# A change to a kernel

A Trainium2 kernel in raw Bass. Each change is traced through the code before it is run; then its result is given, and at the end why.

## The inputs

The reference program's inputs, by name, type and shape:

~~~text
r_bottom_mlp_out: float32 [2048, 128]
ids: int32 [2048, 27]
tbl_0: float32 [1000, 128]
tbl_1: float32 [12500, 128]
tbl_2: float32 [1000, 128]
tbl_3: float32 [1000, 128]
tbl_4: float32 [125000, 128]
tbl_5: float32 [1000, 128]
tbl_6: float32 [1250, 128]
tbl_7: float32 [1250, 128]
tbl_8: float32 [1000, 128]
tbl_9: float32 [1250, 128]
tbl_10: float32 [1000, 128]
tbl_11: float32 [12500, 128]
tbl_12: float32 [1000, 128]
tbl_13: float32 [12500, 128]
tbl_14: float32 [1000, 128]
tbl_15: float32 [1250, 128]
tbl_16: float32 [1250, 128]
tbl_17: float32 [1000, 128]
tbl_18: float32 [1000, 128]
tbl_19: float32 [12500, 128]
tbl_20: float32 [1250, 128]
tbl_21: float32 [1250, 128]
tbl_22: float32 [1250, 128]
tbl_23: float32 [12500, 128]
tbl_24: float32 [1000, 128]
tbl_25: float32 [1250, 128]
tbl_26: float32 [1000, 128]
W_top1: float32 [607, 512]
b_top1: float32 [512]
W_top2: float32 [512, 256]
b_top2: float32 [256]
W_top3: float32 [256, 1]
~~~

## The kernel

This version passes the check below.

~~~python
import concourse.bass as bass
from concourse import mybir
from contextlib import ExitStack
BATCH, FEATURES, D = 2048, 27, 128
SMALL_VOCAB = 1000
ONEHOT_TABLES = 8
BLOCK, HALF, TILE = 512, 256, 128
BLOCKS, TILES = BATCH // BLOCK, BLOCK // TILE
PAD = 32
GROUP = 4
JG = BLOCK // GROUP
PG = FEATURES - 1
PAIRS = FEATURES * PG // 2
CHUNK = PAIRS // 3
H1, H2 = 512, 256
HIGH, LOW = 0, 1
def slots(vocabs):
    onehot = [f for f in range(FEATURES) if vocabs[f] == SMALL_VOCAB][:ONEHOT_TABLES]
    gathered = [f for f in range(FEATURES) if f not in onehot]
    return gathered, onehot
def pair_rows(order):
    rows = []
    for g in range(PG):
        for f in range(g + 1, FEATURES):
            a, b = max(order[f], order[g]), min(order[f], order[g])
            rows.append(D + a * (a - 1) // 2 + b)
    return rows
def dlrm_tower(nc, bottom, ids, ids_onehot, tables, w_bottom_a, w_pairs, w_bottom_b, b1, w2, b2, w3, out):
    fp32, fp32r, i32 = mybir.dt.float32, mybir.dt.float32r, mybir.dt.int32
    ALU = mybir.AluOpType
    ACT = mybir.ActivationFunctionType
    gathered, onehot = slots([t.shape[0] for t in tables])
    NG, NO = len(gathered), len(onehot)
    VB = 8
    VP = SMALL_VOCAB // VB
    VP_A = VP // 16 * 16
    FQ = 4
    TQ = (NG + FQ - 1) // FQ
    RAWS = 5
    OP = NO // 2
    assert NO % 2 == 0 and VP <= 128
    def hot_use(half, p):
        return [("hot", half, p)]
    def tile_use(t):
        return [("tile", t, u) for u in range(TQ)]
    BUILD_ORDER = (hot_use(0, 0) + hot_use(0, 1) + tile_use(0) + hot_use(0, 2) + hot_use(0, 3) + tile_use(1)
                   + tile_use(2)[0:2] + hot_use(1, 0) + tile_use(2)[2:3] + hot_use(1, 1) + tile_use(2)[3:4]
                   + hot_use(1, 2) + tile_use(2)[4:5] + hot_use(1, 3) + tile_use(3))
    BUILDS = len(BUILD_ORDER)
    assert OP == 4 and TQ == 5 and BUILDS % 2 == 0
    def bank_slots(u):
        return range(u * FQ, min((u + 1) * FQ, NG))
    def nth(*use):
        return BUILD_ORDER.index(use)
    def tile_end(t):
        return nth("tile", t, TQ - 1) + 1
    def hot_end(half, p):
        return nth("hot", half, p) + 1
    HOTS = 2 * 2 * NO
    GB = 8
    GU = TILE // GROUP // GB
    GRAMS = TILES * GU
    GC = GROUP * PG
    RB = 4
    RG = (PG + RB - 1) // RB
    M1, M2 = H1 // 128, H2 // 128
    USE_R, USE_G, USE_X = 0, 1, 1 + RG
    USE_1 = USE_X + 3
    USE_2 = USE_1 + M1
    USE_Y = USE_2 + M2
    DENSE = USE_Y + 1
    reader = ["dve"] + ["dve" if u % 2 == 0 else "act" for u in range(RG)] + ["dve"] * 3 + ["dve"] * M1 + ["act"] * M2 + ["act"]
    HIGHS = 1 + 3 + M1
    assert DENSE % 2 == 0 and len(reader) == DENSE
    def read_by(engine, upto):
        return reader[:upto].count(engine)
    ctx = ExitStack()
    with ctx:
        def sb(name, shape, dt):
            return ctx.enter_context(nc.sbuf_tensor(name, shape, dt))
        def sem(name):
            return ctx.enter_context(nc.semaphore(name))
        KIB = 1024
        arena_at = (nc.sbuf_base + 31) // 32 * 32
        arena = sb("arena", [128, 20 * KIB // 4], fp32)
        weight_arena_at = (nc.sbuf_base + 31) // 32 * 32
        weight_arena = sb("weight_arena", [128, 12 * KIB // 4], fp32)
        def in_arena(name, shape, dt, at):
            return nc.alloc_sbuf_tensor_at(name, shape, dt, offset=arena_at + at)
        def in_weight_arena(name, shape, dt, at):
            return nc.alloc_sbuf_tensor_at(name, shape, dt, offset=weight_arena_at + at)
        raw = in_arena("raw", [128, RAWS, VB * D], fp32, 0)
        w1p_raw = in_weight_arena("w1p_raw", [CHUNK, 3, H1], fp32, 0)
        w1b_raw = in_weight_arena("w1b_raw", [128, H1], fp32, 6 * KIB)
        w2_raw = in_weight_arena("w2_raw", [128, M1, H2], fp32, 8 * KIB)
        pairT = in_weight_arena("pairT", [CHUNK, 2, 3, BLOCK], fp32r, 0)
        gram = in_arena("gram", [128, PG, JG], fp32, 0)
        h1 = in_arena("h1", [128, 2, M1, BLOCK], fp32r, 0)
        h2 = in_arena("h2", [128, M2, BLOCK], fp32, 16 * KIB)
        embT = sb("embT", [128, HALF, PAD], fp32)
        rows = sb("rows", [128, 2, NG * D], fp32)
        idx = sb("idx", [128, TILES, FEATURES], i32)
        table = sb("table", [128, NO, 2, VB * D], fp32r)
        id_raw = sb("id_raw", [128, 2, 2, HALF], i32)
        hot = sb("hot", [128, 2, 2, VB // 2, HALF], fp32r)
        vocab_i = sb("vocab_i", [128, VB], i32)
        vocab = sb("vocab", [128, VB], fp32)
        ident = sb("ident", [128, 128], fp32)
        packed = sb("packed", [128, GROUP, PAIRS], fp32)
        w1b_more = packed[:, 0:2, 0:H1 // 2]
        bot = sb("bot", [128, GROUP, D], fp32)
        botT = sb("botT", [128, 2, BLOCK], fp32r)
        w1p = sb("w1p", [CHUNK, 2, 3, H1], fp32r)
        w1b = sb("w1b", [128, 2, H1], fp32r)
        w2s = sb("w2s", [128, 2, M1, H2], fp32r)
        w3s = sb("w3s", [128, M2], fp32)
        b1s = sb("b1s", [128, M1], fp32)
        b2s = sb("b2s", [128, M2], fp32)
        y = sb("y", [128, GROUP], fp32)
        ps_build = [ctx.enter_context(nc.psum_tensor(f"ps_build{i}", [128, 512], fp32)) for i in range(2)]
        ps_gram = [ctx.enter_context(nc.psum_tensor(f"ps_gram{i}", [128, 1024], fp32)) for i in range(2)]
        ps_dense = [ctx.enter_context(nc.psum_tensor(f"ps_dense{i}", [128, 512], fp32)) for i in range(2)]
        consts_made = sem("consts_made")
        weights_in = sem("weights_in")
        idx_in = [sem(f"idx_in{t}") for t in range(TILES)]
        rows_in = [[sem(f"rows_in{s}_{u}") for u in range(TQ)] for s in range(2)]
        raw_in = [sem(f"raw_in{s}") for s in range(RAWS)]
        id_in = [sem(f"id_in{s}") for s in range(2)]
        bot_in = sem("bot_in")
        pad_set = sem("pad_set")
        table_high = sem("table_high")
        table_low = sem("table_low")
        w1b_added = sem("w1b_added")
        weights_high = sem("weights_high")
        weights_low = sem("weights_low")
        loads_begun = sem("loads_begun")
        gathers_begun = sem("gathers_begun")
        hot_made = sem("hot_made")
        hot_used = sem("hot_used")
        built = sem("built")
        emb_done = sem("emb_done")
        grammed = sem("grammed")
        gram_dve = sem("gram_dve")
        gram_act = sem("gram_act")
        densed = sem("densed")
        relu_done = sem("relu_done")
        high_made = sem("high_made")
        dense_dve = sem("dense_dve")
        dense_act = sem("dense_act")
        dve_step = sem("dve_step")
        out_done = sem("out_done")
        dense_read = {"dve": dense_dve, "act": dense_act}
        WEIGHT_LOADS = 7
        FIRST_STEPS = [(0, (0, 1), 0), (1, (0,), 1), (1, (1,), 2), (2, (0,), 3), (2, (1,), 4), (3, (0, 1), None)]
        def second_steps(half):
            return [(u, (0, 1), u - 1 if half == 0 and u in (1, 2) else None) for u in range(GU)]
        def gram_pieces(t, u, k):
            src = ps_gram[u % 2][PAD * k:PAD * (k + 1), :].rearrange("p (h c) -> p h c", h=2)
            src = src[:, :, 0:GB // 2 * GC].rearrange("p h (g c) -> p c h g", g=GB // 2)[:, k * PG:(k + 1) * PG]
            j = (t * GU + u) * GB
            dst = gram[PAD * k:PAD * (k + 1), :, j:j + GB].rearrange("p f (h g) -> p f h g", h=2)
            return dst, src
        def pack_pieces(u):
            for g in range(u * RB, min((u + 1) * RB, PG)):
                n = PG - g
                at = PAIRS - n * (n + 1) // 2
                src = ps_dense[(USE_G + u) % 2][:, (g % RB) * 128:(g % RB + 1) * 128]
                yield packed[:, :, at:at + n], src.rearrange("p (k f) -> p k f", k=GROUP)[:, :, g + 1:FEATURES]
        block = ctx.enter_context(nc.Block())
        @block.sync
        def _(sp):
            def load_idx(at, t):
                sp.dma_start(idx[:, t, :], ids[bass.ds(at, BLOCK), :][t * TILE:(t + 1) * TILE, :]).then_inc(idx_in[t], 16)
            def load_ids(at, n):
                half, p = n // OP, n % OP
                src = ids_onehot[2 * p:2 * p + 2, bass.ds(at, BLOCK)][:, half * HALF:(half + 1) * HALF]
                sp.dma_start(id_raw[:, n % 2, :, :], src.unsqueeze(0).broadcast_to([128, 2, HALF])).then_inc(id_in[n % 2], 16)
            def load_bottom(at):
                src = bottom[bass.ds(at, BLOCK), :].rearrange("(j k) d -> j k d", k=GROUP)
                sp.dma_start(bot[:, :, :], src).then_inc(bot_in, 16)
            def load_table(q):
                src = tables[onehot[q]].rearrange("(p v) d -> p (v d)", v=VB)
                sp.dma_start(raw[0:VP_A, q % RAWS, :], src[0:VP_A, :]).then_inc(raw_in[q % RAWS], 16)
                sp.dma_start(raw[VP_A:VP, q % RAWS, :], src[VP_A:VP, :]).then_inc(raw_in[q % RAWS], 16)
            def store(i, at):
                sp.wait_ge(dense_act, read_by("act", DENSE) * (i + 1))
                sp.sem_inc(loads_begun, 1)
                sp.dma_start(out[bass.ds(at, BLOCK), :].rearrange("(j k) o -> j (k o)", k=GROUP), y[:, :]).then_inc(out_done, 16)
            load_idx(0, 0)
            load_ids(0, 0)
            load_table(0)
            load_table(1)
            load_ids(0, 1)
            load_table(2)
            load_table(3)
            load_idx(0, 1)
            load_table(4)
            load_idx(0, 2)
            load_idx(0, 3)
            for q in range(RAWS, NO):
                sp.wait_ge(table_low, q - RAWS + 1)
                load_table(q)
            load_bottom(0)
            for n in range(2, 2 * OP):
                sp.wait_ge(hot_made, 4 * (n - 1))
                load_ids(0, n)
            with sp.Fori(1, BLOCKS) as i:
                at = sp.snap(i * BLOCK)
                before = sp.snap(i * BLOCK - BLOCK)
                def next_idx(t):
                    for u in range(TQ):
                        sp.wait_ge(rows_in[t % 2][u], 16 * len(bank_slots(u)) * (2 * i - 1 + t // 2))
                        sp.sem_inc(loads_begun, 1)
                    load_idx(at, t)
                def next_ids(n):
                    sp.wait_ge(hot_made, HOTS * i + 4 * (n - 1))
                    sp.sem_inc(loads_begun, 1)
                    load_ids(at, n)
                next_idx(0)
                next_idx(1)
                next_idx(2)
                next_ids(0)
                next_ids(1)
                next_idx(3)
                sp.wait_ge(densed, DENSE * (i - 1) + USE_R + 1)
                sp.sem_inc(loads_begun, 1)
                load_bottom(at)
                for n in range(2, OP + 1):
                    next_ids(n)
                store(i - 1, before)
                for n in range(OP + 1, 2 * OP):
                    next_ids(n)
            store(BLOCKS - 1, BATCH - BLOCK)
            sp.wait_ge(out_done, 16 * BLOCKS)
        @block.gpsimd
        def _(pool):
            nc.gpsimd.iota(vocab_i[:, :], pattern=[[1, VB]], base=0, channel_multiplier=VB).then_inc(consts_made, 1)
            nc.gpsimd.memset(ident[:, :], 0.0).then_inc(consts_made, 1)
            pool.wait_ge(consts_made, 2)
            nc.gpsimd.affine_select(out=ident[:, :], in_=ident[:, :], compare_op=ALU.not_equal, fill=1.0, base=0,
                                    pattern=[[-1, 128]], channel_multiplier=1).then_inc(consts_made, 1)
            def gather(i, t):
                pool.wait_ge(idx_in[t], 16 * (i + 1))
                for u in range(TQ):
                    if t >= 2:
                        pool.wait_ge(built, BUILDS * i + nth("tile", t - 2, u) + 1)
                    elif not (isinstance(i, int) and i == 0):
                        pool.wait_ge(built, BUILDS * (i - 1) + nth("tile", t + 2, u) + 1)
                    pool.sem_inc(gathers_begun, 1)
                    for s in bank_slots(u):
                        f = gathered[s]
                        nc.gpsimd.indirect_dma_start(
                            rows[:, t % 2, s * D:(s + 1) * D], None, tables[f],
                            bass.IndirectOffsetOnAxis(idx[:, t, f:f + 1], 0)).then_inc(rows_in[t % 2][u], 16)
            for t in range(TILES):
                gather(0, t)
            with pool.Fori(1, BLOCKS) as i:
                for t in range(TILES):
                    gather(i, t)
        @block.vector
        def _(dve):
            def low_part(dst, whole, high):
                return nc.vector.tensor_tensor(dst, whole, high.bitcast(fp32), ALU.subtract)
            def split_table(q):
                dve.wait_ge(table_high, q + 1)
                low_part(table[0:VP, q, LOW, :], raw[0:VP, q % RAWS, :], table[0:VP, q, HIGH, :]).then_inc(table_low, 1)
            def make_hot(i, half, p, parts=range(4)):
                n = half * OP + p
                first = isinstance(i, int) and i == 0
                if 0 in parts:
                    dve.wait_ge(id_in[n % 2], 16 * (OP * i + n // 2 + 1))
                for part in parts:
                    q, v0 = part // 2, part % 2
                    if n > 0 and part < 3:
                        dve.wait_ge(hot_used, 3 * (2 * OP * i + n - 1) + part + 1)
                    elif n > 0:
                        dve.wait_ge(built, BUILDS * i + hot_end((n - 1) // OP, (n - 1) % OP))
                    elif not first and part < 3:
                        dve.wait_ge(hot_used, 3 * (2 * OP * i - 1) + part + 1)
                    elif not first:
                        dve.wait_ge(built, BUILDS * (i - 1) + hot_end(1, OP - 1))
                    for v in range(VB // 2):
                        row = v0 * VB // 2 + v
                        last = nc.vector.tensor_scalar(hot[0:VP, q, v0, v, :], id_raw[0:VP, n % 2, q, :],
                                                       vocab[0:VP, row:row + 1], None, ALU.is_equal)
                    last.then_inc(hot_made, 1)
            def empty_gram(i, t, u):
                dve.wait_ge(grammed, GRAMS * i + t * GU + u + 1)
                for k in (0, 1):
                    last = nc.vector.tensor_copy(*gram_pieces(t, u, k))
                last.then_inc(gram_dve, 1)
            def pairs_of_half(i, half, next_hot):
                for n in range(2 * GU):
                    empty_gram(i, 2 * half + n // GU, n % GU)
                    if next_hot and n % 2:
                        make_hot(*next_hot, [n // 2])
            def dense_low(i, w, high_n, dst, high, rows_used=128):
                dve.wait_ge(high_made, HIGHS * i + high_n + 1)
                low_part(dst, ps_dense[w % 2][0:rows_used, :], high).then_inc(dense_dve, 1)
            def pack(i, u):
                dve.wait_ge(densed, DENSE * i + USE_G + u + 1)
                for dst, src in pack_pieces(u):
                    last = nc.vector.tensor_copy(dst, src)
                last.then_inc(dense_dve, 1)
            def dense(i, hots):
                dense_low(i, USE_R, 0, botT[:, LOW, :], botT[:, HIGH, :])
                for u in range(0, RG, 2):
                    pack(i, u)
                    hots(1, u // 2)
                for c in range(3):
                    dense_low(i, USE_X + c, 1 + c, pairT[:, LOW, c, :], pairT[:, HIGH, c, :], CHUNK)
                hots(2, 0)
                for m in range(M1):
                    if m < 3:
                        hots(2, m + 1)
                    dense_low(i, USE_1 + m, 4 + m, h1[:, LOW, m, :], h1[:, HIGH, m, :])
            def add_w1b():
                dve.wait_ge(weights_in, 16 * WEIGHT_LOADS)
                halves = w1b_raw[:, :].rearrange("p (a b) -> p a b", a=2)
                nc.vector.tensor_tensor(halves, halves, w1b_more, ALU.add).then_inc(w1b_added, 1)
            def split_weights():
                dve.wait_ge(weights_high, 3)
                low_part(w1p[:, LOW, :, :], w1p_raw[:, :, :], w1p[:, HIGH, :, :]).then_inc(weights_low, 1)
                low_part(w1b[:, LOW, :], w1b_raw[:, :], w1b[:, HIGH, :]).then_inc(weights_low, 1)
                low_part(w2s[:, LOW, :, :], w2_raw[:, :, :], w2s[:, HIGH, :, :]).then_inc(weights_low, 1)
            def block_work(i, more):
                if not (isinstance(i, int) and i == 0):
                    make_hot(i, 0, 3)
                pairs_of_half(i, 0, (i, 1, 0))
                for p in range(1, OP):
                    make_hot(i, 1, p)
                if isinstance(i, int) and i == 0:
                    add_w1b()
                    split_weights()
                pairs_of_half(i, 1, (i + 1, 0, 0) if more else None)
            nc.vector.memset(embT[:, :, FEATURES:PAD], 0.0).then_inc(pad_set, 1)
            dve.wait_ge(consts_made, 1)
            nc.vector.tensor_copy(vocab[:, :], vocab_i[:, :]).then_inc(dve_step, 1)
            dve.wait_ge(dve_step, 1)
            make_hot(0, 0, 0)
            split_table(0)
            split_table(1)
            for p in range(1, OP):
                make_hot(0, 0, p, [0])
                split_table(2 * p)
                make_hot(0, 0, p, [1])
                split_table(2 * p + 1)
                make_hot(0, 0, p, [2, 3])
            block_work(0, True)
            with dve.Fori(1, BLOCKS - 1) as i:
                dense(i - 1, lambda p, part: make_hot(i, 0, p, [part]))
                block_work(i, True)
            dense(BLOCKS - 2, lambda p, part: make_hot(BLOCKS - 1, 0, p, [part]))
            block_work(BLOCKS - 1, False)
            dense(BLOCKS - 1, lambda p, part: None)
        @block.scalar
        def _(act):
            def load_weights():
                for dst, src in ((w1b_raw[:, :], w_bottom_a), (w1b_more, w_bottom_b.rearrange("p (a b) -> p a b", a=2)),
                                 (w1p_raw[:, :, :], w_pairs.rearrange("(c p) h -> p c h", c=3)),
                                 (w2_raw[:, :, :], w2.rearrange("(c p) h -> p c h", p=128)),
                                 (w3s[:, :], w3), (b1s[:, :], b1), (b2s[:, :], b2)):
                    act.dma_start(dst, src).then_inc(weights_in, 16)
            def split_table(q):
                act.wait_ge(raw_in[q % RAWS], 32 * (q // RAWS + 1))
                nc.scalar.copy(table[0:VP, q, HIGH, :], raw[0:VP, q % RAWS, :]).then_inc(table_high, 1)
            def split_weights():
                act.wait_ge(weights_in, 16 * WEIGHT_LOADS)
                nc.scalar.copy(w1p[:, HIGH, :, :], w1p_raw[:, :, :]).then_inc(weights_high, 1)
                nc.scalar.copy(w2s[:, HIGH, :, :], w2_raw[:, :, :]).then_inc(weights_high, 1)
                act.wait_ge(w1b_added, 1)
                nc.scalar.copy(w1b[:, HIGH, :], w1b_raw[:, :]).then_inc(weights_high, 1)
            def emb_hot(i, half, p):
                s = nth("hot", half, p)
                act.wait_ge(built, BUILDS * i + s + 1)
                nc.scalar.copy(embT[:, :, NG + 2 * p:NG + 2 * p + 2],
                               ps_build[s % 2][:, :].rearrange("p (q b) -> p b q", q=2)).then_inc(emb_done, 1)
            def emb_tile(i, t, banks=range(TQ)):
                for u in banks:
                    s = nth("tile", t, u)
                    n = min(FQ, NG - u * FQ)
                    act.wait_ge(built, BUILDS * i + s + 1)
                    src = ps_build[s % 2][:, 0:n * 128].rearrange("p (f b) -> p b f", f=n)
                    b = t % 2 * TILE
                    nc.scalar.copy(embT[:, b:b + TILE, u * FQ:u * FQ + n], src).then_inc(emb_done, 1)
            def empty_gram(i, t, u):
                act.wait_ge(grammed, GRAMS * i + t * GU + u + 1)
                for k in (2, 3):
                    last = nc.scalar.copy(*gram_pieces(t, u, k))
                last.then_inc(gram_act, 1)
            def pairs_of_half(i, half):
                t = 2 * half
                for u, banks, lookups in FIRST_STEPS:
                    if 1 in banks:
                        empty_gram(i, t, u)
                    if lookups is not None:
                        emb_tile(i, t + 1, [lookups])
                for u, banks, lookups in second_steps(half):
                    empty_gram(i, t + 1, u)
                    if lookups is not None:
                        emb_tile(i, t + 2, [lookups])
            def dense_high(i, w, dst, rows_used=128):
                act.wait_ge(densed, DENSE * i + w + 1)
                nc.scalar.copy(dst, ps_dense[w % 2][0:rows_used, :]).then_inc(high_made, 1)
            def relayout(i):
                dense_high(i, USE_R, botT[:, HIGH, :])
                for u in range(RG):
                    if reader[USE_G + u] == "act":
                        act.wait_ge(densed, DENSE * i + USE_G + u + 1)
                        for dst, src in pack_pieces(u):
                            last = nc.scalar.copy(dst, src)
                        last.then_inc(dense_act, 1)
            def pair_highs(i):
                for c in range(3):
                    dense_high(i, USE_X + c, pairT[:, HIGH, c, :], CHUNK)
            def layer1(i, between=None):
                for m in range(M1):
                    if between is not None:
                        emb_tile(between, 0, [m])
                    w = USE_1 + m
                    act.wait_ge(densed, DENSE * i + w + 1)
                    nc.scalar.activation(ps_dense[w % 2][:, :], ps_dense[w % 2][:, :], ACT.Relu,
                                         bias=b1s[:, m:m + 1]).then_inc(relu_done, 1)
                    act.wait_ge(relu_done, M1 * i + m + 1)
                    nc.scalar.copy(h1[:, HIGH, m, :], ps_dense[w % 2][:, :]).then_inc(high_made, 1)
            def layer2(i, m):
                w = USE_2 + m
                act.wait_ge(densed, DENSE * i + w + 1)
                nc.scalar.activation(h2[:, m, :], ps_dense[w % 2][:, :], ACT.Relu,
                                     bias=b2s[:, m:m + 1]).then_inc(dense_act, 1)
            def layer3(i):
                act.wait_ge(densed, DENSE * i + USE_Y + 1)
                nc.scalar.copy(y[:, :], ps_dense[USE_Y % 2][:, 0:GROUP]).then_inc(dense_act, 1)
            def second_half(i):
                emb_hot(i, 1, 0)
                for p in range(1, OP):
                    emb_tile(i, 2, [p + 1])
                    if isinstance(i, int) and p == 2:
                        split_weights()
                    emb_hot(i, 1, p)
                pairs_of_half(i, 1)
            for q in range(NO):
                split_table(q)
                if q == 3:
                    emb_hot(0, 0, 0)
                if q == 5:
                    emb_hot(0, 0, 1)
            load_weights()
            emb_tile(0, 0)
            emb_hot(0, 0, 2)
            emb_hot(0, 0, 3)
            pairs_of_half(0, 0)
            second_half(0)
            with act.Fori(1, BLOCKS) as i:
                relayout(i - 1)
                emb_hot(i, 0, 0)
                pair_highs(i - 1)
                emb_hot(i, 0, 1)
                layer1(i - 1, i)
                emb_tile(i, 0, [4])
                layer2(i - 1, 0)
                emb_hot(i, 0, 2)
                emb_hot(i, 0, 3)
                layer2(i - 1, 1)
                layer3(i - 1)
                pairs_of_half(i, 0)
                second_half(i)
                act.wait_ge(out_done, 16 * i)
            relayout(BLOCKS - 1)
            pair_highs(BLOCKS - 1)
            layer1(BLOCKS - 1)
            layer2(BLOCKS - 1, 0)
            layer2(BLOCKS - 1, 1)
            layer3(BLOCKS - 1)
        @block.tensor
        def _(pe):
            def build_bank(i, s):
                if s >= 2:
                    pe.wait_ge(emb_done, BUILDS * i + s - 1)
                elif not (isinstance(i, int) and i == 0):
                    pe.wait_ge(emb_done, BUILDS * i)
                return ps_build[s % 2]
            def dense_bank(i, w):
                if w >= 2:
                    e = reader[w - 2]
                    pe.wait_ge(dense_read[e], read_by(e, DENSE) * i + read_by(e, w - 1))
                return ps_dense[w % 2]
            def onehot_pair(i, half, p, parts=range(4)):
                n = half * OP + p
                s = nth("hot", half, p)
                bank = build_bank(i, s) if 0 in parts else ps_build[s % 2]
                for part in parts:
                    q, v0 = part // 2, part % 2
                    if isinstance(i, int) and i == 0 and half == 0 and v0 == 0:
                        pe.wait_ge(table_low, 2 * p + q + 1)
                    pe.wait_ge(hot_made, HOTS * i + 4 * n + part + 1)
                    for v in range(VB // 2):
                        row = (v0 * VB // 2 + v) * D
                        for bits in (HIGH, LOW):
                            last = nc.tensor.matmul(bank[:, q * HALF:(q + 1) * HALF],
                                                    table[0:VP, 2 * p + q, bits, row:row + D],
                                                    hot[0:VP, q, v0, v, :], start=(v0 == v == bits == 0),
                                                    stop=(v0 == 1 and v == VB // 2 - 1 and bits == LOW))
                    last.then_inc(hot_used if part < 3 else built, 1)
            def transpose_tile(i, t, banks=range(TQ)):
                for u in banks:
                    pe.wait_ge(rows_in[t % 2][u], 16 * len(bank_slots(u)) * (2 * i + t // 2 + 1))
                    bank = build_bank(i, nth("tile", t, u))
                    for f, s in enumerate(bank_slots(u)):
                        last = nc.tensor.transpose(bank[:, f * 128:(f + 1) * 128], rows[:, t % 2, s * D:(s + 1) * D],
                                                   ident[:, :])
                    last.then_inc(built, 1)
            def pair_products(i, t, u, banks):
                v = t * GU + u
                if 0 in banks:
                    if u == 0:
                        pe.wait_ge(emb_done, BUILDS * i + max(tile_end(t), hot_end(t // 2, OP - 1)))
                    if v >= 2:
                        pe.wait_ge(gram_dve, GRAMS * i + v - 1)
                        pe.wait_ge(gram_act, GRAMS * i + v - 1)
                for b in banks:
                    for g in range(GB // 2):
                        at = t % 2 * TILE + (u * GB + b * GB // 2 + g) * GROUP
                        c = b * 512 + g * GC
                        last = nc.tensor.matmul(ps_gram[u % 2][:, c:c + GC],
                                                embT[:, at:at + GROUP, :].rearrange("p k f -> p (k f)"),
                                                embT[:, at:at + GROUP, 0:PG], start=True, stop=True)
                if 1 in banks:
                    last.then_inc(grammed, 1)
            def bottom_back(i):
                pe.wait_ge(bot_in, 16 * (i + 1))
                bank = dense_bank(i, USE_R)
                for k in range(GROUP):
                    last = nc.tensor.transpose(bank[:, k * JG:(k + 1) * JG], bot[:, k, :], ident[:, :])
                last.then_inc(densed, 1)
            def relayout(i, banks):
                if 0 in banks:
                    pe.wait_ge(gram_dve, GRAMS * (i + 1))
                    pe.wait_ge(gram_act, GRAMS * (i + 1))
                for u in banks:
                    bank = dense_bank(i, USE_G + u)
                    for g in range(u * RB, min((u + 1) * RB, PG)):
                        last = nc.tensor.transpose(bank[:, (g % RB) * 128:(g % RB + 1) * 128], gram[:, g, :], ident[:, :])
                    last.then_inc(densed, 1)
            def wait_dense(i, upto):
                for e in ("dve", "act"):
                    pe.wait_ge(dense_read[e], read_by(e, DENSE) * i + read_by(e, upto))
            def pairs_back(i, chunks):
                if 0 in chunks:
                    wait_dense(i, USE_X)
                for c in chunks:
                    bank = dense_bank(i, USE_X + c)
                    for k in range(GROUP):
                        last = nc.tensor.transpose(bank[0:CHUNK, k * JG:(k + 1) * JG],
                                                   packed[:, k, c * CHUNK:(c + 1) * CHUNK], ident[:, :])
                    last.then_inc(densed, 1)
            def split_product(bank, w, x, first=False, end=False):
                for m, (a, b) in enumerate(((HIGH, HIGH), (HIGH, LOW), (LOW, HIGH))):
                    last = nc.tensor.matmul(bank[:, :], w(a), x(b), start=(first and m == 0), stop=(end and m == 2))
                return last
            def layer1(i, between=None):
                for m in range(M1):
                    if between is not None:
                        transpose_tile(between, 0, [m])
                    bank = dense_bank(i, USE_1 + m)
                    cols = slice(m * 128, (m + 1) * 128)
                    if m == 0:
                        wait_dense(i, USE_G)
                    split_product(bank, lambda a: w1b[:, a, cols], lambda b: botT[:, b, :], first=True)
                    if m == 0:
                        wait_dense(i, USE_1)
                    for c in range(3):
                        last = split_product(bank, lambda a: w1p[:, a, c, cols], lambda b: pairT[:, b, c, :], end=(c == 2))
                    last.then_inc(densed, 1)
            def layer2(i, m, chunks=range(M1)):
                w = USE_2 + m
                bank = dense_bank(i, w) if 0 in chunks else ps_dense[w % 2]
                cols = slice(m * 128, (m + 1) * 128)
                for c in chunks:
                    if m == 0:
                        wait_dense(i, USE_1 + c + 1)
                    last = split_product(bank, lambda a: w2s[:, a, c, cols], lambda b: h1[:, b, c, :],
                                         first=(c == 0), end=(c == M1 - 1))
                if M1 - 1 in chunks:
                    last.then_inc(densed, 1)
            def layer3(i):
                wait_dense(i, USE_Y)
                bank = dense_bank(i, USE_Y)
                for k in range(GROUP):
                    for c in range(M2):
                        last = nc.tensor.matmul(bank[:, k:k + 1], h2[:, c, k * JG:(k + 1) * JG], w3s[:, c:c + 1],
                                                start=(c == 0), stop=(c == M2 - 1))
                last.then_inc(densed, 1)
            def pairs_of_half(i, half):
                t = 2 * half
                for u, banks, lookups in FIRST_STEPS:
                    pair_products(i, t, u, banks)
                    if lookups is not None:
                        transpose_tile(i, t + 1, [lookups])
                for u, banks, lookups in second_steps(half):
                    pair_products(i, t + 1, u, banks)
                    if lookups is not None:
                        transpose_tile(i, t + 2, [lookups])
            def second_half(i):
                onehot_pair(i, 1, 0)
                for p in range(1, OP):
                    transpose_tile(i, 2, [p + 1])
                    onehot_pair(i, 1, p)
                pairs_of_half(i, 1)
            pe.wait_ge(consts_made, 3)
            onehot_pair(0, 0, 0)
            onehot_pair(0, 0, 1)
            transpose_tile(0, 0)
            onehot_pair(0, 0, 2)
            onehot_pair(0, 0, 3)
            pe.wait_ge(pad_set, 1)
            pairs_of_half(0, 0)
            second_half(0)
            pe.wait_ge(weights_low, 3)
            with pe.Fori(1, BLOCKS) as i:
                onehot_pair(i, 0, 0, [0])
                bottom_back(i - 1)
                relayout(i - 1, [0])
                onehot_pair(i, 0, 0, [1])
                relayout(i - 1, [1, 2])
                onehot_pair(i, 0, 0, [2])
                relayout(i - 1, [3, 4])
                onehot_pair(i, 0, 0, [3])
                relayout(i - 1, [5, 6])
                onehot_pair(i, 0, 1, [0])
                pairs_back(i - 1, [0, 1])
                onehot_pair(i, 0, 1, [1])
                pairs_back(i - 1, [2])
                onehot_pair(i, 0, 1, [2, 3])
                layer1(i - 1, i)
                layer2(i - 1, 0, [0, 1, 2])
                transpose_tile(i, 0, [4])
                layer2(i - 1, 0, [3])
                onehot_pair(i, 0, 2)
                onehot_pair(i, 0, 3)
                layer2(i - 1, 1)
                layer3(i - 1)
                pairs_of_half(i, 0)
                second_half(i)
                pe.wait_ge(dense_act, read_by("act", DENSE) * i)
            bottom_back(BLOCKS - 1)
            relayout(BLOCKS - 1, range(RG))
            pairs_back(BLOCKS - 1, range(3))
            layer1(BLOCKS - 1)
            layer2(BLOCKS - 1, 0)
            layer2(BLOCKS - 1, 1)
            layer3(BLOCKS - 1)
def kernel(**inputs):
    import numpy as _np
    import concourse.bacc as _bacc
    from concourse import mybir as _mybir
    from concourse.bass_utils import run_bass_kernel_spmd as _run
    nc = _bacc.Bacc("TRN2", target_bir_lowering=False, num_devices=1)
    tables = [_np.asarray(inputs[f"tbl_{f}"]) for f in range(FEATURES)]
    ids = _np.asarray(inputs["ids"])
    w1 = _np.asarray(inputs["W_top1"])
    gathered, onehot = slots([t.shape[0] for t in tables])
    layouts = {
        "bottom": _np.asarray(inputs["r_bottom_mlp_out"]),
        "ids": ids,
        "ids_onehot": ids[:, onehot].T,
        "w_bottom_a": w1[0:D],
        "w_pairs": w1[pair_rows(gathered + onehot)],
        "w_bottom_b": w1[D + PAIRS:],
        "b1": _np.asarray(inputs["b_top1"]).reshape(H1 // 128, 128).T,
        "w2": _np.asarray(inputs["W_top2"]),
        "b2": _np.asarray(inputs["b_top2"]).reshape(H2 // 128, 128).T,
        "w3": _np.asarray(inputs["W_top3"]).reshape(H2 // 128, 128).T,
    }
    arrays, args = {}, {}
    def operand(name, a):
        a = _np.ascontiguousarray(a)
        arrays[name + "_dram"] = a
        return nc.dram_tensor(name + "_dram", a.shape, _mybir.dt.from_np(a.dtype), kind="ExternalInput").ap()
    for name, a in layouts.items():
        args[name] = operand(name, a)
    args["tables"] = [operand(f"tbl_{f}", t) for f, t in enumerate(tables)]
    args["out"] = nc.dram_tensor("y_dram", (BATCH, 1), _mybir.dt.float32, kind="ExternalOutput").ap()
    dlrm_tower(nc, **args)
    r = _run(nc, [arrays], core_ids=[0])
    return r.results[0]["y_dram"]
~~~

## The check

Each version is built for the chip and then run in the instruction-level simulator with its race detector on. The run must end, and the outputs must be finite and agree with the reference within bounds. A version can fail by a data race, a semaphore race, a deadlock, NaN or inf, wrong values, a read of memory that it has not written, or a refusal by the build. The simulator fills memory that was never written with NaN and refuses most reads of bytes that still belong to an earlier tile.

## Change 1, to the kernel above

~~~diff
--- before.py
+++ after.py
@@ -20,8 +20,8 @@
     return gathered, onehot
 def pair_rows(order):
     rows = []
-    for g in range(PG):
-        for f in range(g + 1, FEATURES):
+    for f in range(1, FEATURES):
+        for g in range(f):
             a, b = max(order[f], order[g]), min(order[f], order[g])
             rows.append(D + a * (a - 1) // 2 + b)
     return rows
@@ -39,15 +39,19 @@
     RAWS = 5
     OP = NO // 2
     assert NO % 2 == 0 and VP <= 128
-    def hot_use(half, p):
-        return [("hot", half, p)]
-    def tile_use(t):
-        return [("tile", t, u) for u in range(TQ)]
-    BUILD_ORDER = (hot_use(0, 0) + hot_use(0, 1) + tile_use(0) + hot_use(0, 2) + hot_use(0, 3) + tile_use(1)
-                   + tile_use(2)[0:2] + hot_use(1, 0) + tile_use(2)[2:3] + hot_use(1, 1) + tile_use(2)[3:4]
-                   + hot_use(1, 2) + tile_use(2)[4:5] + hot_use(1, 3) + tile_use(3))
+    def hot_use(half, p, bank):
+        return [(("hot", half, p), bank)]
+    def tile_use(t, first_bank):
+        return [(("tile", t, u), (first_bank + u) % 2) for u in range(TQ)]
+    first, inner = tile_use(2, 0)[:2], [(use, (1 - b)) for use, b in tile_use(2, 0)[2:]]
+    build_plan = (hot_use(0, 0, 0) + hot_use(0, 1, 1) + tile_use(0, 0) + hot_use(0, 2, 1) + hot_use(0, 3, 0)
+                  + tile_use(1, 1) + first
+                  + inner[0:1] + hot_use(1, 0, 0) + inner[1:2] + hot_use(1, 1, 1) + inner[2:3] + hot_use(1, 2, 0)
+                  + hot_use(1, 3, 1) + tile_use(3, 0))
+    BUILD_ORDER = [use for use, _ in build_plan]
+    BUILD_BANK = [bank for _, bank in build_plan]
     BUILDS = len(BUILD_ORDER)
-    assert OP == 4 and TQ == 5 and BUILDS % 2 == 0
+    assert OP == 4 and TQ == 5
     def bank_slots(u):
         return range(u * FQ, min((u + 1) * FQ, NG))
     def nth(*use):
@@ -61,6 +65,7 @@
     GU = TILE // GROUP // GB
     GRAMS = TILES * GU
     GC = GROUP * PG
+    GR = (GROUP - 1) * PAD + PG
     RB = 4
     RG = (PG + RB - 1) // RB
     M1, M2 = H1 // 128, H2 // 128
@@ -94,7 +99,7 @@
         w1b_raw = in_weight_arena("w1b_raw", [128, H1], fp32, 6 * KIB)
         w2_raw = in_weight_arena("w2_raw", [128, M1, H2], fp32, 8 * KIB)
         pairT = in_weight_arena("pairT", [CHUNK, 2, 3, BLOCK], fp32r, 0)
-        gram = in_arena("gram", [128, PG, JG], fp32, 0)
+        gram = in_arena("gram", [GR, PG, JG], fp32, 0)
         h1 = in_arena("h1", [128, 2, M1, BLOCK], fp32r, 0)
         h2 = in_arena("h2", [128, M2, BLOCK], fp32, 16 * KIB)
         embT = sb("embT", [128, HALF, PAD], fp32)
@@ -155,17 +160,18 @@
         def second_steps(half):
             return [(u, (0, 1), u - 1 if half == 0 and u in (1, 2) else None) for u in range(GU)]
         def gram_pieces(t, u, k):
-            src = ps_gram[u % 2][PAD * k:PAD * (k + 1), :].rearrange("p (h c) -> p h c", h=2)
+            rows_k = slice(PAD * k, min(PAD * (k + 1), GR))
+            src = ps_gram[u % 2][rows_k, :].rearrange("p (h c) -> p h c", h=2)
             src = src[:, :, 0:GB // 2 * GC].rearrange("p h (g c) -> p c h g", g=GB // 2)[:, k * PG:(k + 1) * PG]
             j = (t * GU + u) * GB
-            dst = gram[PAD * k:PAD * (k + 1), :, j:j + GB].rearrange("p f (h g) -> p f h g", h=2)
+            dst = gram[rows_k, :, j:j + GB].rearrange("p f (h g) -> p f h g", h=2)
             return dst, src
         def pack_pieces(u):
-            for g in range(u * RB, min((u + 1) * RB, PG)):
-                n = PG - g
-                at = PAIRS - n * (n + 1) // 2
-                src = ps_dense[(USE_G + u) % 2][:, (g % RB) * 128:(g % RB + 1) * 128]
-                yield packed[:, :, at:at + n], src.rearrange("p (k f) -> p k f", k=GROUP)[:, :, g + 1:FEATURES]
+            for n in range(u * RB, min((u + 1) * RB, PG)):
+                f = n + 1
+                at = f * (f - 1) // 2
+                src = ps_dense[(USE_G + u) % 2][:, (n % RB) * 128:(n % RB + 1) * 128]
+                yield packed[:, :, at:at + f], src.rearrange("p (k g) -> p k g", k=GROUP)[:, :, 0:f]
         block = ctx.enter_context(nc.Block())
         @block.sync
         def _(sp):
@@ -303,7 +309,6 @@
                     last = nc.vector.tensor_copy(dst, src)
                 last.then_inc(dense_dve, 1)
             def dense(i, hots):
-                dense_low(i, USE_R, 0, botT[:, LOW, :], botT[:, HIGH, :])
                 for u in range(0, RG, 2):
                     pack(i, u)
                     hots(1, u // 2)
@@ -329,6 +334,7 @@
                 pairs_of_half(i, 0, (i, 1, 0))
                 for p in range(1, OP):
                     make_hot(i, 1, p)
+                dense_low(i, USE_R, 0, botT[:, LOW, :], botT[:, HIGH, :])
                 if isinstance(i, int) and i == 0:
                     add_w1b()
                     split_weights()
@@ -374,13 +380,13 @@
                 s = nth("hot", half, p)
                 act.wait_ge(built, BUILDS * i + s + 1)
                 nc.scalar.copy(embT[:, :, NG + 2 * p:NG + 2 * p + 2],
-                               ps_build[s % 2][:, :].rearrange("p (q b) -> p b q", q=2)).then_inc(emb_done, 1)
+                               ps_build[BUILD_BANK[s]][:, :].rearrange("p (q b) -> p b q", q=2)).then_inc(emb_done, 1)
             def emb_tile(i, t, banks=range(TQ)):
                 for u in banks:
                     s = nth("tile", t, u)
                     n = min(FQ, NG - u * FQ)
                     act.wait_ge(built, BUILDS * i + s + 1)
-                    src = ps_build[s % 2][:, 0:n * 128].rearrange("p (f b) -> p b f", f=n)
+                    src = ps_build[BUILD_BANK[s]][:, 0:n * 128].rearrange("p (f b) -> p b f", f=n)
                     b = t % 2 * TILE
                     nc.scalar.copy(embT[:, b:b + TILE, u * FQ:u * FQ + n], src).then_inc(emb_done, 1)
             def empty_gram(i, t, u):
@@ -388,13 +394,15 @@
                 for k in (2, 3):
                     last = nc.scalar.copy(*gram_pieces(t, u, k))
                 last.then_inc(gram_act, 1)
-            def pairs_of_half(i, half):
+            def pairs_of_half(i, half, dense=None):
                 t = 2 * half
                 for u, banks, lookups in FIRST_STEPS:
                     if 1 in banks:
                         empty_gram(i, t, u)
                     if lookups is not None:
                         emb_tile(i, t + 1, [lookups])
+                    if u == 0 and dense is not None:
+                        layer3(dense)
                 for u, banks, lookups in second_steps(half):
                     empty_gram(i, t + 1, u)
                     if lookups is not None:
@@ -403,7 +411,6 @@
                 act.wait_ge(densed, DENSE * i + w + 1)
                 nc.scalar.copy(dst, ps_dense[w % 2][0:rows_used, :]).then_inc(high_made, 1)
             def relayout(i):
-                dense_high(i, USE_R, botT[:, HIGH, :])
                 for u in range(RG):
                     if reader[USE_G + u] == "act":
                         act.wait_ge(densed, DENSE * i + USE_G + u + 1)
@@ -432,12 +439,13 @@
                 act.wait_ge(densed, DENSE * i + USE_Y + 1)
                 nc.scalar.copy(y[:, :], ps_dense[USE_Y % 2][:, 0:GROUP]).then_inc(dense_act, 1)
             def second_half(i):
-                emb_hot(i, 1, 0)
-                for p in range(1, OP):
-                    emb_tile(i, 2, [p + 1])
-                    if isinstance(i, int) and p == 2:
+                for p in range(OP - 1):
+                    emb_tile(i, 2, [p + 2])
+                    emb_hot(i, 1, p)
+                    if isinstance(i, int) and p == 1:
                         split_weights()
-                    emb_hot(i, 1, p)
+                emb_hot(i, 1, OP - 1)
+                dense_high(i, USE_R, botT[:, HIGH, :])
                 pairs_of_half(i, 1)
             for q in range(NO):
                 split_table(q)
@@ -462,8 +470,7 @@
                 emb_hot(i, 0, 2)
                 emb_hot(i, 0, 3)
                 layer2(i - 1, 1)
-                layer3(i - 1)
-                pairs_of_half(i, 0)
+                pairs_of_half(i, 0, i - 1)
                 second_half(i)
                 act.wait_ge(out_done, 16 * i)
             relayout(BLOCKS - 1)
@@ -475,11 +482,13 @@
         @block.tensor
         def _(pe):
             def build_bank(i, s):
-                if s >= 2:
-                    pe.wait_ge(emb_done, BUILDS * i + s - 1)
+                before = [n for n in range(s) if BUILD_BANK[n] == BUILD_BANK[s]]
+                if before:
+                    pe.wait_ge(emb_done, BUILDS * i + before[-1] + 1)
                 elif not (isinstance(i, int) and i == 0):
-                    pe.wait_ge(emb_done, BUILDS * i)
-                return ps_build[s % 2]
+                    last = max(n for n in range(BUILDS) if BUILD_BANK[n] == BUILD_BANK[s])
+                    pe.wait_ge(emb_done, BUILDS * (i - 1) + last + 1)
+                return ps_build[BUILD_BANK[s]]
             def dense_bank(i, w):
                 if w >= 2:
                     e = reader[w - 2]
@@ -488,7 +497,7 @@
             def onehot_pair(i, half, p, parts=range(4)):
                 n = half * OP + p
                 s = nth("hot", half, p)
-                bank = build_bank(i, s) if 0 in parts else ps_build[s % 2]
+                bank = build_bank(i, s) if 0 in parts else ps_build[BUILD_BANK[s]]
                 for part in parts:
                     q, v0 = part // 2, part % 2
                     if isinstance(i, int) and i == 0 and half == 0 and v0 == 0:
@@ -522,9 +531,9 @@
                     for g in range(GB // 2):
                         at = t % 2 * TILE + (u * GB + b * GB // 2 + g) * GROUP
                         c = b * 512 + g * GC
-                        last = nc.tensor.matmul(ps_gram[u % 2][:, c:c + GC],
-                                                embT[:, at:at + GROUP, :].rearrange("p k f -> p (k f)"),
-                                                embT[:, at:at + GROUP, 0:PG], start=True, stop=True)
+                        last = nc.tensor.matmul(ps_gram[u % 2][0:GR, c:c + GC],
+                                                embT[:, at:at + GROUP, :].rearrange("p k g -> p (k g)")[:, 0:GR],
+                                                embT[:, at:at + GROUP, 1:FEATURES], start=True, stop=True)
                 if 1 in banks:
                     last.then_inc(grammed, 1)
             def bottom_back(i):
@@ -539,8 +548,9 @@
                     pe.wait_ge(gram_act, GRAMS * (i + 1))
                 for u in banks:
                     bank = dense_bank(i, USE_G + u)
-                    for g in range(u * RB, min((u + 1) * RB, PG)):
-                        last = nc.tensor.transpose(bank[:, (g % RB) * 128:(g % RB + 1) * 128], gram[:, g, :], ident[:, :])
+                    for n in range(u * RB, min((u + 1) * RB, PG)):
+                        last = nc.tensor.transpose(bank[:, (n % RB) * 128:(n % RB) * 128 + GR], gram[0:GR, n, :],
+                                                   ident[0:GR, 0:GR])
                     last.then_inc(densed, 1)
             def wait_dense(i, upto):
                 for e in ("dve", "act"):
@@ -591,21 +601,27 @@
                         last = nc.tensor.matmul(bank[:, k:k + 1], h2[:, c, k * JG:(k + 1) * JG], w3s[:, c:c + 1],
                                                 start=(c == 0), stop=(c == M2 - 1))
                 last.then_inc(densed, 1)
-            def pairs_of_half(i, half):
+            def pairs_of_half(i, half, dense=None):
                 t = 2 * half
                 for u, banks, lookups in FIRST_STEPS:
                     pair_products(i, t, u, banks)
                     if lookups is not None:
                         transpose_tile(i, t + 1, [lookups])
+                    if u == 0 and dense is not None:
+                        layer3(dense)
                 for u, banks, lookups in second_steps(half):
                     pair_products(i, t + 1, u, banks)
                     if lookups is not None:
                         transpose_tile(i, t + 2, [lookups])
             def second_half(i):
-                onehot_pair(i, 1, 0)
-                for p in range(1, OP):
-                    transpose_tile(i, 2, [p + 1])
-                    onehot_pair(i, 1, p)
+                for p in range(OP - 1):
+                    onehot_pair(i, 1, p, [0, 1])
+                    transpose_tile(i, 2, [p + 2])
+                    onehot_pair(i, 1, p, [2, 3])
+                onehot_pair(i, 1, OP - 1)
+                if not isinstance(i, int):
+                    pe.wait_ge(dense_act, read_by("act", DENSE) * i)
+                bottom_back(i)
                 pairs_of_half(i, 1)
             pe.wait_ge(consts_made, 3)
             onehot_pair(0, 0, 0)
@@ -619,7 +635,6 @@
             pe.wait_ge(weights_low, 3)
             with pe.Fori(1, BLOCKS) as i:
                 onehot_pair(i, 0, 0, [0])
-                bottom_back(i - 1)
                 relayout(i - 1, [0])
                 onehot_pair(i, 0, 0, [1])
                 relayout(i - 1, [1, 2])
@@ -639,11 +654,8 @@
                 onehot_pair(i, 0, 2)
                 onehot_pair(i, 0, 3)
                 layer2(i - 1, 1)
-                layer3(i - 1)
-                pairs_of_half(i, 0)
+                pairs_of_half(i, 0, i - 1)
                 second_half(i)
-                pe.wait_ge(dense_act, read_by("act", DENSE) * i)
-            bottom_back(BLOCKS - 1)
             relayout(BLOCKS - 1, range(RG))
             pairs_back(BLOCKS - 1, range(3))
             layer1(BLOCKS - 1)
~~~

### Trace

1. Hunks in order.
- `pair_rows`: rows are now listed f-major.
- Build plan: `BUILD_ORDER` plus new `BUILD_BANK` (`ps_build` 0/1), and the parity assert goes.
- `GR = 3*32+26 = 122`. `gram` has 122 partitions.
- `gram_pieces` clips rows to `GR`; `pack_pieces` is f-major (`ps_dense`, `packed`).
- DVE: `dense_low(i, USE_R, ...)` leaves `dense` and enters `block_work`, ahead of `add_w1b` (`high_made`, `dense_dve`, `botT`).
- ACT: embedding copies use `BUILD_BANK`; `layer3` moves after the u=0 step of the first half; `dense_high(i, USE_R, ...)` leaves `relayout` and ends the prologue of `second_half`; `split_weights` is now called at p == 1.
- PE: `build_bank` waits by bank; products are `[0:GR]` by features 1..26; transposes use `ident[0:GR, 0:GR]`; `layer3` is deferred; `second_half` is re-interleaved; `bottom_back(i)` goes there with the `dense_act` wait.

2. Pair layout. The product puts (k, g) on partition 32k+g and (k', f-1) on column 26k'+f-1. `gram_pieces` keeps k'=k: for k=3 it takes partitions 96..121 and columns 78..103. The transpose of `gram[0:122, n, :]` gives [128, 122], with `in_` on 122 partitions and the identity 122 by 122, so the contraction sizes agree. `pack_pieces` takes g = 0..n of each 32-wide group; the highest column read is 96+25 = 121, inside the 122 written. For n=0 `at`=0 with width 1; for n=25 `at`=325 with width 26, ending at 351 = PAIRS. `pair_rows` lists f=1..26, g<f, the same order. Layout closes.

3. Operand legality. Output is 122 partitions from 0 and 104 columns inside one 2 KiB bank; c + GC = 512+312+104 = 928 at most. Stationary has 122 columns. The Trainium skill's PSUM page limits a matmul output to 512 fp32 in one bank; that holds. Columns 122..127 of each transpose slot are unread.

4. Build banks. Positions: 0 hot00 b0; 1 hot01 b1; 2-6 tile0 0,1,0,1,0; 7 b1; 8 b0; 9-13 tile1 1,0,1,0,1; 14 t2u0 b0; 15 t2u1 b1; 16 t2u2 b1; 17 hot10 b0; 18 t2u3 b0; 19 hot11 b1; 20 t2u4 b1; 21 hot12 b0; 22 hot13 b1; 23-27 tile3 0,1,0,1,0. BUILDS = 28.
Does an unfinished one-hot pair share a bank with the tile transposed in its middle? Never. Completion order on `built` is 16, 17, 18, 19, 20, 21, 22, which matches the issue order of the last instructions, and ACT's `emb_tile(i, 2, [p + 2])` then `emb_hot(i, 1, p)` uses the same order.
Waits: hot10 needs `emb_done` 15, t2u2 16, hot11 17, t2u3 18, hot12 19, t2u4 20, hot13 21. None needs its own later copy. Closed as far as banks go.

5. Dense counts. Reader has 12 dve and 6 act uses, DENSE = 18, HIGHS = 8. In block i, `densed` goes: Y of i-1 in the first half, then R of i at 18i+1. `bottom_back(i)` first waits `dense_act` for 6i, so banks 0 (w=16) and 1 (w=17) are free. `botT` is rewritten only after `densed` from PE, which follows `layer1(i-1)` in PE order; matmuls complete in order by the TensorE page. `dense_dve` is 12i+1 after R(i), which `dense_bank(i, 2)` needs. These counts are consistent.

6. Bot load. Block i's load waits `densed` >= 18(i-1)+1, given by `bottom_back(i-1)` in the previous second half. For block 0 the load precedes everything needed. No cycle there.

7. Arena. `gram` is 26*128*4 = 13312 bytes; `h2` starts at 16384, so deferred `layer3` reads untouched bytes. `h1` is overlaid by `gram`, but the gram copies wait `grammed`, which PE raises after `layer2(i-1, 1)`. Closed.

8. First block across DVE and ACT: does the moved R pair still mesh with the weight preparation?
DVE in `block_work(0, True)`: `pairs_of_half(0, ...)`, `make_hot(0, 1, 1..3)`, then `dense_low(i, USE_R, 0, ...)`, which does `dve.wait_ge(high_made, HIGHS * i + high_n + 1)` = `high_made` >= 1. Only afterwards comes `add_w1b()`, which alone raises `w1b_added`.
ACT in `second_half(0)`: p=0: t2u2, hot10. p=1: t2u3, hot11, then `split_weights()`, since i is an int. Its last wait is `act.wait_ge(w1b_added, 1)`. `dense_high(i, USE_R, ...)` stands after the loop and after `emb_hot(i, 1, OP - 1)`.

9. Is `high_made` raised by anything earlier? Its only increments are in `dense_high` and ACT's `layer1`. In block 0, before `second_half(0)`, ACT runs `split_table`, `emb_hot`, `emb_tile`, `load_weights`, and `pairs_of_half(0, 0)` with `dense=None`; none increments it. So `high_made` = 0 when ACT reaches `w1b_added`. ACT's queue is strict FIFO, so `dense_high` cannot pass the wait.

10. Does each side reach its wait? ACT needs `weights_in` at 112, from its own seven loads, and `built` up to 20 (hot11): both arrive. DVE's last hot needs `built` >= 22 (hot12): PE's hot12 needs `emb_done` 19 and t2u4 needs 20, both given by ACT before `split_weights`. So DVE reaches `high_made` >= 1 and stops. PE proceeds to hot13, which needs `emb_done` 21, the t2u4 copy that ACT has not reached, so PE stops too. ACT waits on DVE, DVE waits on ACT.

11. Earlier failures? Before this point, block 0's builds up to hot12 and its first-half products run; steps 2 to 4 found no fault in them. The pad memset is still covered by `pad_set`, and feature columns 1..26 are covered by the `emb_done` wait at u == 0.

12. Forecast: layouts, banks and dense counters close, but the first block holds a certain cycle on every schedule: ACT waits `w1b_added`, DVE waits `high_made`. The run should stop in a deadlock before any output is stored.

Verdict before the run: it deadlocks (chance of passing: 2 in 100).

### Result

The version deadlocked.

~~~text
DeadlockException: Deadlock detected!
simulate(): machine quiescent with 26 timeline(s) still parked — deadlock:
  core 0 I-1085: parked on SemWait { wait: SyncWait { sync_type: semaphore, id: 141, ant_name: Some("high_made"), wait_mode: sem_ge_imm, wait_value: Some(1), wait_reg: None }, receive_overhead_ns: 7 }
  core 0 I-1936: parked on SemWait { wait: SyncWait { sync_type: semaphore, id: 127, ant_name: Some("w1b_added"), wait_mode: sem_ge_imm, wait_value: Some(1), wait_reg: None }, receive_overhead_ns: 8 }
[cut]
~~~

## Trying a fix

Steps 8 to 10 found this cycle. I-1085 is DVE's wait for `high_made` >= 1 in the moved `dense_low`; I-1936 is ACT's wait for `w1b_added` >= 1. The rest is cut. DVE must prepare the weights before waiting for R's high part.

~~~diff
--- before.py
+++ after.py
@@ -335,8 +335,8 @@
                 for p in range(1, OP):
                     make_hot(i, 1, p)
-                dense_low(i, USE_R, 0, botT[:, LOW, :], botT[:, HIGH, :])
                 if isinstance(i, int) and i == 0:
                     add_w1b()
                     split_weights()
+                dense_low(i, USE_R, 0, botT[:, LOW, :], botT[:, HIGH, :])
                 pairs_of_half(i, 1, (i + 1, 0, 0) if more else None)
             nc.vector.memset(embT[:, :, FEATURES:PAD], 0.0).then_inc(pad_set, 1)
~~~

DVE now reaches `add_w1b()` once `built` is 22, which needs, of ACT's embedding copies, only the twenty that ACT issues before its wait. ACT then raises `weights_high` to 3, finishes its copies and raises `high_made`, so DVE passes both waits. Semaphore totals and buffers do not change, and later blocks keep their order. The remaining risk is a fault in the deferred `layer3`, the new banks or the 122-row layout that the deadlock hid; the recounted waits show none. Chance of passing: 88 in 100.

The patched version passed the check.

The run confirms that the reordered block 0 ends and that outputs agree in the simulator; the patched version was not run on a chip. The patch cures the fault and keeps the change's banks, `GR` layout and deferred `layer3`. It gives up only block 0's placing of the low `botT` part before weight preparation. Calling ACT's `split_weights()` after `dense_high` is another place to mend, which no run tested; DVE's order had to change only as long as ACT's stayed as it was.

## Why change 1 failed

The rule comes from the code: each queue runs its own waits in program order, so two queues deadlock when each waits for an increment that the other issues only after its own wait. Two handshakes may stand in opposite orders on the two queues as long as no such cycle of waits results. In the starting kernel the USE_R `dense_low` sat in `dense`, after all of `block_work(0, True)`, and `dense_high` sat in `relayout`, after `second_half(0)`. The Trainium skill's page on debugging hangs lists unsatisfiable semaphore waits as a cause, so a chip would hang too (not run).

The trace in hindsight. Steps 8 to 10 decided the case and hold, counts included. The run of the failing version confirms the pair of waits. The patched version keeps the new banks, the `GR` layout and the deferred `layer3` and passes, which supports the closings of steps 2 to 7 for the simulator. No second fault showed, and no step rested on left-out lines.

To carry over. When a producer and consumer pair moves between places on two engine queues, compare its place relative to every other cross-engine handshake on both queues, especially one-time work in the first block such as weight preparation.
